# A change to a kernel

A Trainium2 kernel in raw Bass. Each change is traced through the code before it is run; then its result is given, and at the end why.

## The inputs

From the reference program:

~~~python
kernel_name = 'mk_adaln_d1_jaxref_r8_2eb056'
~~~

The reference program's inputs, by name, type and shape:

~~~text
L0_attn_x: float32 [2, 1024, 128]
L0_attn_W_dq: float32 [128, 32]
L0_attn_W_uq: float32 [32, 128]
L0_attn_W_dkv: float32 [128, 32]
L0_attn_W_uk: float32 [32, 128]
L0_attn_W_uv: float32 [32, 128]
L0_attn_W_o: float32 [128, 128]
L0_ffn_Wr1: float32 [128, 32]
L0_ffn_br1: float32 [32]
L0_ffn_Wr2: float32 [32, 8]
L0_ffn_br2: float32 [8]
L0_ffn_Ws1: float32 [128, 512]
L0_ffn_bs1: float32 [512]
L0_ffn_Ws2: float32 [512, 128]
L0_ffn_bs2: float32 [128]
L0_ffn_We1: float32 [8, 128, 512]
L0_ffn_be1: float32 [8, 512]
L0_ffn_We2: float32 [8, 512, 128]
L0_ffn_be2: float32 [8, 128]
L0_c: float32 [2, 128]
L0_wmod: float32 [128, 768]
~~~

## The kernel

This version passes the check below. Parts that the changes do not touch are left out, as marked.

~~~python
from contextlib import ExitStack
import concourse.bass as bass
from concourse import mybir
ALU = mybir.AluOpType
ACT = mybir.ActivationFunctionType
AX_X = mybir.AxisListType.X
F32 = mybir.dt.float32
BF16 = mybir.dt.bfloat16
U32 = mybir.dt.uint32
I32 = mybir.dt.int32
P = 128
LOWEST = -3.0e38
ONES2 = 1.0019378662109375
EPS = 1e-5
HQ = 4
DK = 8
VW = 32
CROSS = 72
HALF = 512
QW = HQ * HALF
NBUF = 5
def max_units():
    out = []
    for c in range(2):
        for i in range(4 * c, 4 * c + 4):
            w = P * (i - 4 * c + 1)
            n = HALF // w if w < 384 else 1
            if c:
                out += [(c, i, h, 1, 0, HALF, False, 0) for h in range(HQ)]
            out += [(c, i, h, n, HALF * c, w, True, c) for h in range(0, HQ, n)]
    return out
def score_units():
    out = []
    for c in range(2):
        for j in range(4 * c + 4):
# ... lines 36 to 38 left out
            out += [(c, j, h, n, q0, w, P * j == q0) for h in range(0, HQ, n)]
# ... lines 40 to 83 left out
def attention_order(tasks):
# ... lines 85 to 129 left out
    order += [("begin", 0, 0), ("half", 3, 0), ("half", 3, 1), ("first", 0, 0), UPS[0], UPS[1]]
    for i in range(ROUTED):
# ... lines 132 to 134 left out
        if i in LISTS:
            order += [("list", LISTS[i][0], part) for part in LISTS[i][1]]
# ... lines 137 to 144 left out
def unit_banks(units, turned_out):
    last_of, held, prior = {}, [], []
    last, chain, ring = False, 0, 0
    after = units.index(turned_out)
    lent = None
    for a, (kind, t, k) in enumerate(units):
        last = last or kind == "half"
# ... lines 152 to 170 left out
def adaln_layer(nc, x, cT, wmod, wdqT, wdkvT, wuq, wuk, wuv, wo, wr1, br1, wr2, br2,
                ws1, ws2, bs2, we1, we2, be2, b1T, out):
    B, S, C = x.shape
    assert (B, S, C) == (2, 1024, 128)
    NT = B * S // P
# ... lines 176 to 178 left out
    NQ = 16 // HQ
# ... lines 180 to 208 left out
    with ExitStack() as ctx:
# ... lines 210 to 236 left out
        after = sb("after", [P, HQ, P], BF16)
# ... lines 238 to 253 left out
        eps = sb("eps", [P, NT], F32)
        hT = sb("hT", [P, NT * P], F32)
        parts = sb("parts", [P, 2, 3, NT * P], BF16)
        valt = sb("valt", [P, NT, C], F32)
        S3 = sb("S3", [P, 3, 2, HQ * S], BF16)
        vb = sb("vb", [P, 2, 8, HQ, VW], F32)
        pr = sb("pr", [P, NBUF, HQ, HALF], F32)
        mxp = sb("mxp", [P, 2, 2, HQ, 4], F32)
        negm = sb("negm", [P, 2, HQ * 4], F32)
        negr = sb("negr", [P, 2, HQ * 4], F32)
        neg3 = sb("neg3", [P, 2, 3, HQ * 4], BF16)
        negT = sb("negT", [3 * HQ * 4, 2, P], BF16)
        osb = sb("osb", [P, 2, 512], F32)
        r1 = osb
        rden = sb("rden", [P, 2, 4, HQ], F32)
        attn = sb("attn", [P, NT, C], F32)
        xn = attn
        raw = [attn[:, 4 * k:4 * k + 4, :].rearrange("p n c -> p (n c)") for k in (2, 3)] + [
            hT[:, HALF * k:HALF * k + HALF] for k in range(2)]
        gsgn, gabs = (raw[k].rearrange("p (k b c) -> p k b c", k=2, b=B) for k in range(2))
        ones3 = pr[0:3, NBUF - 1, 0, 0:HALF // 2].bitcast(BF16)
        aT = [hT[:, 1024:1536], hT[:, 1536:2048], hT[:, 1536:2048], osb[:, 0, :]]
        sT = [[pr[:, c, f, :] for f in range(NF)] for c in range(4)]
        weights = S3[:, 0:2, :, :].rearrange("p s a n -> p (s a n)").bitcast(F32).rearrange("p (e n) -> p e n", e=NE)
        free = parts[:, :, :, :].rearrange("p a b n -> p (a b n)")
        yk = free[:, 0:4 * NT * C].bitcast(F32).rearrange("p (n k c) -> p n k c", k=2, c=C)
        late = S3[:, 2, :, :].rearrange("p a n -> p (a n)").bitcast(F32)
        acc = late[:, 0:NT * C].rearrange("p (n c) -> p n c", c=C)
        yst = late[:, 2048:2048 + ROWS * C].rearrange("p (n c) -> p n c", c=C)
        xrow = sb("xrow", [P, XR, ROWW], F32)
        xTg = sb("xTg", [P, 2, C], F32)
        yout = attn
        junk = valt[:, :, :].rearrange("p n c -> p (n c)")[:, 0:(NE + SPARE) * ROWW].rearrange("p (r c) -> p r c", c=ROWW)
        junki = junk.bitcast(I32)
        rowsk = free[:, 0:2 * 16 * ROWW].bitcast(F32).rearrange("p (g n k c) -> p g n k c", g=2, n=4, k=2)
        rowski = free[:, 0:2 * 16 * ROWW].bitcast(I32).rearrange("p (g n k c) -> p g n k c", g=2, n=4, k=2)
        wcur = vb[:, :, :, :, :].rearrange("p a j h c -> p a (j h c)")
        hid = pr[:, 4, 0:2, :]
        h2T = hT
        r1T = free[0:33, 8192:8192 + 2 * NT * P].bitcast(F32)
        rowm = free[:, 6400:6400 + 4 * B * C].bitcast(F32).rearrange("p (k b c) -> p k b c", k=2, b=B)
        lg = sb("lg", [P, NT, NE], F32)
        gt = sb("gt", [P, NT, NE], F32)
        pg = sb("pg", [P, NT, 2], F32)
        gsm = sb("gsm", [P, NT], F32)
        top = sb("top", [P, NT, 8], F32)
        topi = sb("topi", [P, NT, 8], U32)
        topf = sb("topf", [P, NT, 2], F32)
        tw = sb("tw", [P, NT, 2], F32)
        sel = sb("sel", [P, 4, 2, 4, NE], F32)
        chosen = sb("chosen", [P, 5 * NE], BF16)
        upper = sb("upper", [P, P], BF16)
        ones = sb("ones", [P, P], BF16)
        carry = sb("carry", [P, NE], F32)
        place = sb("place", [P, 4, NE], F32)
        place1 = sb("place1", [P, 2, 4, NE], F32)
        rowi = sb("rowi", [P, 4, 2, 4], I32)
        at_e = sb("at_e", [P, NE + 1], F32)
        upto = sb("upto", [P, NE, NE], F32)
        numt = sb("numt", [P, max(TILES)], F32)
        full_e = sb("full_e", [P, NE], F32)
        more_e = sb("more_e", [P, NE], F32)
        below = sb("below", [P, NE, NE], F32)
        ends_e = sb("ends_e", [P, NE], F32)
        gap_e = sb("gap_e", [P, NE], F32)
        took_e = sb("took_e", [P, NE], F32)
        past = sb("past", [P, max(TILES), NE], F32)
        pastw = sb("pastw", [P, max(TILES), NE], F32)
        tile_e = sb("tile_e", [P, max(TILES)], F32)
        tile_q = sb("tile_q", [P, max(TILES)], F32)
        tile_i = sb("tile_i", [P, ROUTED], I32)
        tile_r = sb("tile_r", [P, ROUTED], I32)
        rowz = sb("rowz", [P, NE], I32)
        idle = sb("idle", [P, 256], F32)
        bcur = sb("bcur", [P, FREE, NF], F32)
        turned = sb("turned", [P, 2], F32)
        sh_up = sb("sh_up", [P, FF], F32)
        sh_dn = sb("sh_dn", [P, NF, C], F32)
        NH = HQ * NQ
        kd = nc.dram_tensor("k_parts", [B, NQ, DK, 3, HQ + 1, S], BF16, kind="Internal").ap()
# ... lines 334 to 340 stand in the diff
            shift_ready yk_in0 yk_in1 yk_in2 yk_in3 bg_ready chosen_ready rowmod_ready h2_ready
            xt_ready xt_done up_w down_w hid_ready y_done
            const_ready pad_ready chain_v chain_p chain_a cs_ready csb_ready comp_ready wqkv_ready mod_ready mod_done r1b_ready ones_ready
            var_ready std_ready xn_ready xT_ready hT_ready qk_ready hi_ready r1_ready mid_ready lo_ready
            v_ready v_done aux_ready aux_free negm_ready neg3_ready score_ready exp_done
            vb_ready pv_done o_done var2_ready
            xn2_ready gx_ready up_ready dn_ready acc_done y_ready wog_ready
            act_free rowm_ready gs_ready""".split()
        s = {n: sem(n) for n in names}
        x_in = [s[f"x_in{k}"] for k in range(4)]
        parts_out = [s["parts_out0"], s["parts_out1"]]
        s_in = [s[f"s_in{k}"] for k in range(3)]
        rows_in = [s[f"rows_in{k}"] for k in range(XR)]
        sent = [s[f"sent{k}"] for k in range(4)]
        y_stored = [s[f"y_stored{k}"] for k in range(ROWS)]
        yk_in = [s[f"yk_in{k}"] for k in range(4)]
        block = ctx.enter_context(nc.Block())
        QK = [(b, kq, half) for b in range(B) for half in range(2) for kq in range(2)]
        done = lambda b, kq, half: QK.index((b, kq, half)) + 1
        qk_bank = [bank[2], oacc[:, 0, :], oacc[:, 1, :]]
        STATS = [slice(0, 4), slice(4, 8), slice(8, 16)]
        def freed(x):
            return (s["act_free"] if x in ON_ACT else s["aux_free"], FREED[x])
        def score_bank(g):
            return bank[(WIDE + (g - WIDE) % 4) % 3 if (g - WIDE) % 4 < 3 else 3] if g >= WIDE else bank[g % RING]
        def place_of(t):
            return (t + 1) % 3, t // NQ, t % NQ
        @block.sync
        def _(sp):
            xv = x.rearrange("b (n p) c -> p (b n) c", p=P)
            def load_x(g):
                sp.dma_start(x_sb[:, 4 * g:4 * g + 4, :], xv[:, 4 * g:4 * g + 4, :]).then_inc(x_in[g], 16)
            load_x(0)
            for dst, src in ((wd_sb[:, 0, :], wdqT), (wd_sb[:, 1, :], wdkvT), (wu_sb[:, 0, :], wuq),
                             (wu_sb[:, 1, :], wuk), (wu_sb[:, 2, :], wuv)):
                sp.dma_start(dst, src).then_inc(s["wq_in"], 16)
            for g in range(1, 4):
                load_x(g)
            sp.dma_start(wo_sb[:, :], wo).then_inc(s["wo_in"], 16)
            sp.wait_ge(s["ones_ready"], 1)
            for r3 in range(3):
                sp.dma_start(S3[CROSS:CROSS + 3, r3, 0, :].rearrange("r (m n) -> r m n", n=HALF),
                             ones3.unsqueeze(1).broadcast_to([3, HQ * S // HALF, HALF])).then_inc(s["ones_out"], 16)
            def store_first(half):
                cols = slice(HALF * half, HALF * half + HALF)
                for kq in range(2):
                    for part in range(3):
# ... lines 388 to 394 stand in the diff
                    sp.wait_ge((s["hi_ready"], s["mid_ready"], s["lo_ready"])[part], done(b, 0, 1))
                    sp.dma_start(kd[b, u0:NQ, :, part, 0:HQ, :].rearrange("u d h n -> (u d) h n"),
                                 parts[DK * HQ * u0:P, 0, part, b * S:(b + 1) * S]).then_inc(parts_out[b], 16)
                for part in range(3):
                    sp.wait_ge((s["hi_ready"], s["mid_ready"], s["lo_ready"])[part], done(b, 1, 1))
                    for c in range(2):
                        cols = slice(b * S + HALF * c, b * S + HALF * c + HALF)
                        sp.dma_start(qd[b, c, part, u0:NQ, :, :, :].rearrange("u d h n -> (u d h) n"),
                                     parts[DK * HQ * u0:P, 1, part, cols]).then_inc(parts_out[b], 16)
            def load_k(t, cols, sem):
                r3, b, u = place_of(t)
                src = kd[b, u, :, :, 0:HQ, cols].rearrange("d a h n -> (d a) h n")
                for a in range(3):
                    sp.dma_start(S3[24 * a:24 * a + 24, r3, 0, :].rearrange("r (h n) -> r h n", h=HQ)[:, :, cols],
                                 src).then_inc(sem, 16)
            def load_q(t, c, sem):
                r3, b, u = place_of(t)
                for a in range(3):
                    src = qd[b, c, a, u].rearrange("d h n -> d (h n)")
                    sp.dma_start(S3[24 * a:24 * a + 24, r3, 1, QW * c:QW * c + QW],
                                 src.unsqueeze(1).broadcast_to([DK, 3, QW])).then_inc(sem, 16)
            def load(t):
                r3, b, _ = place_of(t)
                sp.wait_ge(parts_out[b], 16 * 9)
                if t >= 3:
                    sp.wait_ge(s["score_ready"], NU * (t - 2))
                load_k(t, slice(0, S), s_in[r3])
                for c in range(2):
                    load_q(t, c, s_in[r3])
            def neg_rows(t, c):
                r3, _, _ = place_of(t)
                sp.wait_ge(*freed(("turn", t, c)))
                sp.dma_start(S3[CROSS:CROSS + 3, r3, 1, QW * c:QW * c + QW].rearrange("r (s q) -> r s q", q=P),
                             negT[:, c, :]).then_inc(s["negrow"], 16)
            for c in range(2):
# ... lines 430 to 437 stand in the diff
            neg_rows(0, 1)
            load(2)
            sp.wait_ge(x_in[3], 16)
            for dst, src in ((wr1_sb[:, :], wr1), (br1_sb[:, :], br1), (wr2_sb[0:32, :], wr2),
                             (wr2_sb[32:33, :], br2),
                             (be2_sb[:, :, :], be2.unsqueeze(0).broadcast_to([P, NE, C])),
                             (bs2_sb[:, :], bs2.broadcast_to([P, C])),
                             (b1_sb[:, :], b1T), (sh_up[:, :], ws1),
                             (sh_dn[:, :, :], ws2.rearrange("(f p) c -> p f c", p=P))):
                sp.dma_start(dst, src).then_inc(s["w2_in"], 16)
            for t in range(1, T):
                for c in range(2):
                    neg_rows(t, c)
                    if t == 2 and c == 0:
                        store_parts(1)
                if t + 2 < T:
                    load(t + 2)
            sp.wait_ge(s["score_ready"], NU * (T - 1))
            sp.dma_start(weights[:, :, 0:FF], we1.rearrange("e c f -> c e f")).then_inc(s["ew_in"], 16)
            for f in range(NF):
                sp.dma_start(weights[:, :, FF + C * f:FF + C * f + C],
                             we2.rearrange("e (f p) c -> f p e c", p=P)[f]).then_inc(s["ew_in"], 16)
            def load_rows(i):
                phase = max(p for p in range(3) if FIRST_TILE[p] <= i)
                if i == FIRST_TILE[phase]:
                    sp.wait_ge(s["list_ready"], phase + 1)
                    for g in range((0, 2, 3)[phase], phase + 2):
                        sp.wait_ge(sent[g], 16 * 8)
                    if phase == 2:
                        sp.wait_ge(s["filled"], 16 * (NE + 1))
                if i >= XR:
                    sp.wait_ge(y_stored[(i - XR) % ROWS], 16 * ((i - XR) // ROWS + 1))
                at = sp.value_load(tile_r[0:1, i:i + 1], min_val=0, max_val=P * (NE * REGION + SPARE - 1))
                sp.dma_start(xrow[:, i % XR, :], xd[bass.ds(at, P), :]).then_inc(rows_in[i % XR], 16)
            sp.wait_ge(s["blank_ready"], 1)
            sp.dma_start(xd[NE * REGION * P:, :].rearrange("(d p) c -> p d c", p=P),
                         junk[:, NE:, :]).then_inc(s["filled"], 16)
            for i in range(FIRST_TILE[2]):
                load_rows(i)
            sp.wait_ge(s["rowz_ready"], 1)
            for e in range(NE):
                at = sp.value_load(rowz[0:1, e:e + 1], min_val=0, max_val=P * (NE * REGION - 1))
                sp.dma_start(xd[bass.ds(at, P), :], junk[:, e, :]).then_inc(s["filled"], 16)
            for i in range(FIRST_TILE[2], ROUTED):
                load_rows(i)
            for j in range(ROWS):
                sp.wait_ge(y_stored[j], 16 * len(range(j, ROUTED, ROWS)))
            for g in range(4):
                sp.dma_start(yk[:, 4 * g:4 * g + 4, :, :],
                             yd[0:2 * TOK, :].rearrange("(p n k) c -> p n k c", n=NT, k=2)[:, 4 * g:4 * g + 4, :, :]
                             ).then_inc(yk_in[g], 16)
            yv = out.rearrange("b (n p) c -> p (b n) c", p=P)
            for g in range(4):
                sp.wait_ge(s["y_ready"], g + 1)
                sp.dma_start(yv[:, 4 * g:4 * g + 4, :], yout[:, 4 * g:4 * g + 4, :]).then_inc(s["y_out"], 16)
            sp.wait_ge(s["y_out"], 64)
        @block.gpsimd
        def _(pool):
            link = [0]
            def chained(ins):
                link[0] += 1
                ins.then_inc(s["chain_p"], 1)
                pool.wait_ge(s["chain_p"], link[0])
            chained(pool.memset(ident[:, :], 0.0))
            chained(pool.affine_select(out=ident[:, :], in_=ident[:, :], compare_op=ALU.not_equal, fill=1.0,
                                       base=0, pattern=[[-1, P]], channel_multiplier=1))
            pool.tensor_copy(identb[:, :], ident[:, :]).then_inc(s["const_ready"], 1)
            chained(pool.memset(after[:, :, :], 0.0))
            pool.affine_select(out=after[:, :, :], in_=after[:, :, :], compare_op=ALU.is_ge, fill=LOWEST,
                               base=0, pattern=[[0, HQ], [1, P]], channel_multiplier=-1).then_inc(s["const_ready"], 1)
            chained(pool.memset(later[:, :], 0.0))
            pool.affine_select(out=later[:, HALF - P:HALF], in_=later[:, HALF - P:HALF], compare_op=ALU.is_ge,
                               fill=LOWEST, base=0, pattern=[[-1, P]], channel_multiplier=1).then_inc(s["const_ready"], 1)
            pool.memset(mxp[:, :, :, :, :], LOWEST).then_inc(s["const_ready"], 1)
            pool.iota(iota8[:, :], pattern=[[1, NE]], base=0, channel_multiplier=0,
                      allow_small_or_imprecise_dtypes=True).then_inc(s["const_ready"], 1)
            chained(pool.memset(ones3[:, :].bitcast(F32), ONES2))
            pool.sem_inc(s["ones_ready"], 1)
            pool.wait_ge(s["const_ready"], 5)
            def low(n, r):
                b, kq, half = QK[n]
                cols = slice(b * S + 512 * half, b * S + 512 * half + 512)
                pool.wait_ge(s["mid_ready"], n + 1)
                pool.tensor_tensor(parts[:, kq, 2, cols], r, parts[:, kq, 1, cols],
                                   ALU.subtract).then_inc(s["lo_ready"], 1)
                pool.wait_ge(s["lo_ready"], n + 1)
            def residue(n):
                b, kq, half = QK[n]
                cols = slice(b * S + 512 * half, b * S + 512 * half + 512)
                pool.wait_ge(*freed(("proj", n, 0)))
                pool.wait_ge(s["hi_ready"], n + 1)
                pool.tensor_tensor(raw[n % 4], raw[n % 4], parts[:, kq, 0, cols],
# ... lines 530 to 533 left out
            chained(pool.memset(vb[:, :, :, :, DK:DK + 1], 1.0))
# ... lines 535 to 559 left out
            def values(t):
                _, b, u = place_of(t)
# ... lines 562 to 567 left out
                src = valt[:, 8 * b:8 * b + 8, HQ * DK * u:HQ * DK * u + HQ * DK]
                pool.tensor_copy(vb[:, t % 2, :, :, 0:DK],
                                 src.rearrange("p j (h d) -> p j h d", h=HQ)).then_inc(s["vb_ready"], 1)
# ... lines 571 to 584 left out
            def scaled_rows(g):
# ... lines 586 to 592 left out
                chained(pool.tensor_tensor(own[:, :, 0, 0:C], xn[:, 4 * g:4 * g + 4, :],
                                           rowm[:, 1, g // 2:g // 2 + 1, :].broadcast_to([P, 4, C]), ALU.mult))
                pool.iota(rowski[:, g % 2, :, :, C], pattern=[[2, 4], [1, 2]], base=8 * g, channel_multiplier=2 * NT)
            def second_rows(g):
                own = rowsk[:, g % 2, :, :, :]
                chained(pool.tensor_tensor(own[:, :, 1, 0:C], own[:, :, 0, 0:C],
                                           rowm[:, 0, g // 2:g // 2 + 1, :].broadcast_to([P, 4, C]), ALU.add))
            def first_rows(g):
                own = rowsk[:, g % 2, :, :, :]
                pool.tensor_tensor(own[:, :, 0, 0:C], own[:, :, 0, 0:C],
                                   rowm[:, 0, g // 2:g // 2 + 1, :].broadcast_to([P, 4, C]), ALU.add).then_inc(s["h2_ready"], 1)
# ... lines 604 to 607 left out
            def add_bias(g):
                b = g // 2
                tiles = slice(4 * g, 4 * g + 4)
                pool.tensor_tensor(x_sb[:, tiles, :], x_sb[:, tiles, :],
                                   bg[:, b:b + 1, :].broadcast_to([P, 4, C]), ALU.add).then_inc(s["x3_ready"], 1)
# ... lines 613 to 657 left out
                            scaled_rows(g)
                        elif step == NORM_AT + 11:
                            second_rows(g)
                        elif step == NORM_AT + 13:
                            first_rows(g)
                        elif step == NORM_AT + 15:
                            add_bias(g)
                    norms = [(g, step + 1) for g, step in norms if step < NORM_AT + 15]
                    for n, step in split:
                        if step == RES_AT:
                            residue(n)
                        elif step == LOW_AT:
                            low(n, raw[n % 4])
                    split = [(n, step + 1) for n, step in split if step < LOW_AT]
                    at = NU * t + k
                    if sends and sends[0][0] <= at:
                        pool.wait_ge(s["score_ready"], at)
                        send(*sends.pop(0)[1])
                elif kind == "pf" and t < 2:
                    first = max([at + SEND_LAG] + [x[0] + SEND_EVERY for x in sends])
                    sends += [(first + SEND_EVERY * m, (t, m // 2, m % 2)) for m in range(8)]
                elif kind == "pf" and t == 2:
                    sends += [(0, (t, m // 2, m % 2)) for m in range(8)]
                elif kind == "pf":
                    for m in range(8):
                        send(t, m // 2, m % 2)
                    add_bias(t)
                elif kind == "tail":
                    for _ in range(min(2, len(sends))):
                        send(*sends.pop(0)[1])
                    scatter(t)
        @block.scalar
        def _(act):
            act.dma_start(cT_sb[:, :], cT).then_inc(s["c_in"], 16)
            act.dma_start(wmod_sb[:, 0:2 * C], wmod[:, 0:2 * C]).then_inc(s["wm_in0"], 16)
            act.dma_start(wmod_sb[:, 2 * C:], wmod[:, 2 * C:]).then_inc(s["wm_in1"], 16)
            act.wait_ge(s["c_in"], 16)
            act.activation(cs[:, :], cT_sb[:, :], ACT.Silu).then_inc(s["cs_ready"], 1)
            def root(k):
                ns = STATS[k]
                act.wait_ge(s["var_ready"], k + 1)
                act.activation(std[:, ns], var[:, ns], ACT.Sqrt).then_inc(s["std_ready"], 1)
            def h_out(g):
                act.wait_ge(s["xT_ready"], g + 1)
                if g == 0:
                    act.wait_ge(s["mod_done"], 1)
                act.activation(hT[:, 512 * g:512 * g + 512], bank[g % 2], ACT.Identity,
                               bias=modT[:, 0, g // 2:g // 2 + 1],
                               scale=scl[:, 0, g // 2:g // 2 + 1]).then_inc(s["hT_ready"], 1)
            def hi(n):
                b, kq, half = QK[n]
                if n < 4:
                    act.wait_ge(s["qk_ready"], n + 1)
                else:
                    act.wait_ge(*freed(("proj", n, 0)))
                act.activation(parts[:, kq, 0, b * S + 512 * half:b * S + 512 * half + 512],
                               qk_bank[n % 3] if n < 4 else raw[n % 4], ACT.Copy).then_inc(s["hi_ready"], 1)
            def mid(n):
                b, kq, half = QK[n]
                if n < 4:
                    act.wait_ge(s["r1_ready"], n + 1)
                else:
                    act.wait_ge(s["r1b_ready"], n - 3)
                act.activation(parts[:, kq, 1, b * S + 512 * half:b * S + 512 * half + 512], r1[:, n % 2, :] if n < 4 else raw[n % 4],
                               ACT.Copy).then_inc(s["mid_ready"], 1)
            def v_out(g):
                act.wait_ge(s["v_ready"], g + 1)
                act.activation(
                    valt[:, 4 * g:4 * g + 4, :], bank[g].rearrange("p (n c) -> p n c", n=4),
                    ACT.Copy).then_inc(s["v_done"], 1)
            root(0)
            h_out(0)
            root(1)
            hi(0)
            hi(1)
            mid(0)
            mid(1)
            h_out(1)
            root(2)
            hi(2)
# ... lines 738 to 743 stand in the diff
                act.activation(xn[:, n, :], x_sb[:, n, :], ACT.Identity, bias=shift[:, n:n + 1], scale=rst[:, n:n + 1]
                               ).then_inc(s["xn_ready"], 1)
# ... lines 746 to 751 stand in the diff
                c, j, h, n, q0, w, _ = SCORE[k]
                g = NU * t + k
                group = NG * t + GROUPS.index((c, j))
                if h == 0 and group >= NBUF:
                    act.wait_ge(s["pv_done"], group - NBUF + 1)
                act.wait_ge(s["score_ready"], g + 1)
                src = score_bank(g)[:, 0:n * w].rearrange("p (h n) -> p h n", h=n)
                at = q0 - HALF * c
                act.activation(pr[:, group % NBUF, h:h + n, at:at + w], src, ACT.Exp,
                               scale=float(DK) ** -0.5).then_inc(s["exp_done"], 1)
            def o_out(t, c):
                act.wait_ge(s["pv_done"], NG * t + LAST_GROUP[c] + 1)
                if t >= 1:
                    act.wait_ge(s["aux_ready"], PLACE["out", t - 1, c] + 1)
                for cols in ([slice(0, 256), slice(256, 512)] if (t, c) == (T - 1, 1) else [slice(0, 512)]):
                    act.activation(osb[:, c, cols], oacc[:, c, cols], ACT.Copy).then_inc(s["o_done"], 1)
            def raw_out(n, a):
                act.wait_ge(s["aux_ready"], a + 1)
                act.activation(raw[n % 4], unit[a], ACT.Copy).then_inc(s["act_free"], 1)
            def value_out(g, a):
                act.wait_ge(s["aux_ready"], a + 1)
                act.activation(valt[:, 4 * g:4 * g + 4, :], unit[a].rearrange("p (n c) -> p n c", n=4),
                               ACT.Copy).then_inc(s["act_free"], 1)
            def attn_turned(g, h, a):
                n, w = span(g, h)
                act.wait_ge(s["aux_ready"], a + 1)
                act.activation(aT[g][:, P * n - 512 * g:P * (n + w) - 512 * g], unit[a][:, 0:P * w],
                               ACT.Copy).then_inc(s["act_free"], 1)
            def hidden_turned(g, h, a):
                n, w = span(g, h)
                act.wait_ge(s["aux_ready"], a + 1)
                act.wait_ge(s["lo_ready"], 8)
                act.activation(h2T[:, P * n:P * (n + w)], unit[a][:, 0:P * w], ACT.Identity,
                               bias=modT[:, 3, g // 2:g // 2 + 1],
                               scale=scl[:, 1, g // 2:g // 2 + 1]).then_inc(s["act_free"], 1)
            def router_relu(g, h, a):
                n, w = span(g, h)
                act.wait_ge(s["aux_ready"], a + 1)
                act.wait_ge(s["pad_ready"], 1)
                act.activation(r1T[0:32, P * n:P * (n + w)], unit[a][0:32, 0:P * w], ACT.Relu,
                               bias=br1_sb[:, 0:1]).then_inc(s["act_free"], 1)
            shared_bias = b1_sb[:, NF * NE:NF * NE + NF]
            def up_silu(c, f, a):
                act.wait_ge(s["aux_ready"], a + 1)
                act.activation(sT[c][f], unit[a], ACT.Silu, bias=shared_bias[:, f:f + 1]).then_inc(s["act_free"], 1)
            def x_copy(i):
                act.wait_ge(s["xt_ready"], i + 1)
                act.activation(xTg[:, i % 2, :], mx[:, 1, 0:P], ACT.Copy).then_inc(s["xt_done"], 1)
            def silu_tile(i):
                act.wait_ge(s["up_ready"], i + 1)
                if i >= 2:
                    act.wait_ge(s["dn_ready"], i - 1)
                for f in range(NF):
                    ins = act.activation(hid[:, i % 2, P * f:P * f + P], sc[:, i % 2, P * f:P * f + P], ACT.Silu,
                                         bias=bcur[:, i % FREE, f:f + 1])
                ins.then_inc(s["hid_ready"], 1)
            weighed = []
            split = []
            for kind, t, k in ORDER:
                if kind == "score":
                    exps(t, k)
                    for n, step in split:
                        if step == HI_AT:
                            hi(n)
                        elif step == MID_AT:
                            mid(n)
                    split = [(n, step + 1) for n, step in split if step < MID_AT]
                    if weighed and weighed[0][0] <= NU * t + k:
                        o_out(*weighed.pop(0)[1])
                    at = NU * t + k
                elif kind == "proj":
                    raw_out(t, PLACE[kind, t, k])
                    split.append((t, 0))
                elif kind == "val":
                    value_out(t, PLACE[kind, t, k])
                elif kind == "weigh" and k in LAST_GROUP:
                    weighed.append((at + 1, (t, LAST_GROUP.index(k))))
                elif kind == "out" and weighed and weighed[0][1] == (t, k):
                    o_out(*weighed.pop(0)[1])
                elif (kind, t, k) in ON_ACT:
# ... lines 832 to 840 left out
                elif kind == "begin":
                    o_out(*weighed.pop(0)[1])
                    x_copy(0)
                    act.wait_ge(s["w2_in"], 16 * 9)
# ... lines 845 to 865 left out
        def _(dve):
# ... lines 867 to 894 left out
            def residue(n):
                b, kq, half = QK[n]
# ... lines 897 to 899 left out
                dve.tensor_tensor(r1[:, n % 2, :], qk_bank[n % 3],
                                  parts[:, kq, 0, b * S + 512 * half:b * S + 512 * half + 512],
# ... lines 902 to 931 left out
            def mod_out(a):
# ... lines 933 to 935 left out
                for b in range(B):
                    ins = dve.tensor_copy(csB[:, b, :], cs[:, b:b + 1].broadcast_to([P, P]))
                ins.then_inc(s["csb_ready"], 1)
            def gates_out(a):
# ... lines 940 to 948 left out
                dve.wait_ge(s["wo_in"], 16)
# ... lines 950 to 952 left out
                dve.wait_ge(s["w2_in"], 16 * 9)
                dve.tensor_tensor(bg[:, :, :], gB[:, 1, :, :], bs2_sb[:, :].unsqueeze(1).broadcast_to([P, B, C]),
# ... lines 955 to 972 left out
            def second_stats(g, part):
                if part == 0 or g == 3:
                    dve.wait_ge(*freed(("wo", g, part if g == 3 else 0)))
                for n in range(4 * g + 2 * part, 4 * g + 2 * part + 2):
# ... lines 977 to 1021 left out
            def best_index(g, part):
                for n in range(4 * g + 2 * part, 4 * g + 2 * part + 2):
# ... lines 1024 to 1046 left out
            def neg_out(t, c, a):
                dve.wait_ge(s["aux_ready"], a + 1)
                if t >= 1:
                    dve.wait_ge(s["negrow"], 16 * (2 * t + c - 1))
                dve.tensor_copy(negT[:, c, :], unit[a][0:3 * HQ * 4, 0:64].bitcast(BF16)).then_inc(s["aux_free"], 1)
# ... lines 1052 to 1055 left out
            def part_out(t, c, i, w, a):
                _, b, u = place_of(t)
                dve.wait_ge(s["aux_ready"], a + 1)
                ps = unit[a][:, 0:P * w].rearrange("p (i h c) -> p i h c", i=w, h=HQ)
                chained(dve.reciprocal(rden[:, c, i:i + w, :], ps[:, :, :, DK]))
                dst = attn[:, 8 * b + 4 * c + i:8 * b + 4 * c + i + w, HQ * DK * u:HQ * DK * u + HQ * DK]
                dve.tensor_tensor(dst.rearrange("p i (h c) -> p i h c", h=HQ), ps[:, :, :, 0:DK],
                                  rden[:, c, i:i + w, :].unsqueeze(3).broadcast_to([P, w, HQ, DK]),
                                  ALU.mult).then_inc(s["aux_free"], 1)
            def choose(g):
                ns = slice(4 * g, 4 * g + 4)
                chained(dve.tensor_copy(topf[:, ns, :], topi[:, ns, 0:2]))
                chained(dve.tensor_tensor(sel[:, g], iota8[:, :].unsqueeze(1).unsqueeze(1).broadcast_to([P, 2, 4, NE]),
                                          topf[:, ns, :].rearrange("p n k -> p k n").unsqueeze(3).broadcast_to([P, 2, 4, NE]),
# ... lines 1070 to 1072 left out
            def slots_of(g, a):
# ... lines 1074 to 1077 left out
                chained(dve.tensor_tensor(place[:, :, :], pfx[:, 0:4, :], carry[:, :].unsqueeze(1).broadcast_to([P, 4, NE]),
                                          ALU.add))
                dve.tensor_tensor(carry[:, :], carry[:, :], pfx[:, 4, :], ALU.add).then_inc(s["aux_free"], 1)
                chained(dve.tensor_tensor(place1[:, :, :, :], place[:, :, :].unsqueeze(1).broadcast_to([P, 2, 4, NE]), sel[:, g],
# ... lines 1082 to 1089 left out
            def tile_list(p, part):
                n, at = TILES[p], FIRST_TILE[p]
                if part == 0:
                    half = (1 - P) / (2 * P) if p < 2 else (P - 1) / (2 * P)
                    chained(dve.tensor_scalar(full_e[:, :], carry[:, :], 1.0 / P, half, ALU.mult, ALU.add))
# ... lines 1095 to 1097 left out
                elif part == 1:
                    chained(dve.tensor_tensor(below[:, :, :], more_e[:, :].unsqueeze(1).broadcast_to([P, NE, NE]),
                                              upto[:, :, :], ALU.mult))
                    chained(dve.tensor_reduce(ends_e[:, :], below[:, :, :], AX_X, ALU.add))
                    chained(dve.tensor_tensor(past[:, 0:n, :], numt[:, 0:n].unsqueeze(2).broadcast_to([P, n, NE]),
                                              ends_e[:, :].unsqueeze(1).broadcast_to([P, n, NE]), ALU.is_ge))
                elif part == 2:
                    chained(dve.tensor_tensor(pastw[:, 0:n, :], past[:, 0:n, :],
                                              gap_e[:, :].unsqueeze(1).broadcast_to([P, n, NE]), ALU.mult))
# ... lines 1107 to 1119 left out
            def shared_out(c, a):
                gate = gB[:, 1, c // 2:c // 2 + 1, :].broadcast_to([P, 4, C])
# ... lines 1122 to 1130 left out
            def up_copy(i):
                if i == 0:
                    dve.wait_ge(s["ew_in"], 16 * (NF + 1))
# ... lines 1134 to 1145 left out
            def y_out(i):
# ... lines 1147 to 1151 left out
            def gate_sums():
                chained(dve.tensor_tensor(gt[:, :, :], lg[:, :, :], top[:, :, 0:1].broadcast_to([P, NT, NE]), ALU.subtract))
# ... lines 1154 to 1158 left out
            for kind, t, k in ORDER:
# ... lines 1160 to 1233 left out
                elif kind == "half":
# ... lines 1235 to 1251 left out
                elif kind == "tail":
                    y_out(t)
# ... lines 1254 to 1263 left out
            for g in range(4):
                tiles = slice(4 * g, 4 * g + 4)
                gate = gB[:, 1, g // 2:g // 2 + 1, :].broadcast_to([P, 4, C])
# ... lines 1267 to 1274 left out
        def _(pe):
# ... lines 1276 to 1282 left out
            pe.wait_ge(s["wm_in0"], 16)
# ... lines 1284 to 1287 left out
            pe.wait_ge(s["wq_in"], 80)
# ... lines 1289 to 1300 left out
            def project_to(dst, n):
                b, kq, half = QK[n]
                return pe.matmul(dst, wqkv[:, 1 - kq, :], hT[:, b * S + 512 * half:b * S + 512 * half + 512],
# ... lines 1304 to 1341 left out
            def mod_late(a):
                pe.wait_ge(s["wm_in1"], 16)
# ... lines 1344 to 1356 left out
            def max_scores(t, k, a):
                c, i, h0, n, k0, w, diagonal, _ = MAXU[k]
                r3, _, _ = place_of(t)
# ... lines 1360 to 1363 left out
                if t == 0 and k in (0, LAST_MAX[0] + 1):
                    pe.wait_ge(s[f"first_in{c}"], 16 * 6)
                dst = unit[a]
                for m in range(n):
                    q = QW * (i // 4) + HALF * (h0 + m) + P * (i % 4)
                    kk = S * (h0 + m) + k0
                    ins = pe.matmul(dst[:, w * m:w * m + w], S3[0:CROSS, r3, 1, q:q + P],
                                    S3[0:CROSS, r3, 0, kk:kk + w], start=(m == 0), stop=True,
                                    skip_group_check=(m > 0))
                ins.then_inc(s["aux_ready"], 1)
            def turn_max(t, c, a):
                pe.wait_ge(s["neg3_ready"], 2 * t + c + 1)
                ring_free(a)
                pe.transpose(unit[a][0:3 * HQ * 4, 0:64].bitcast(BF16),
                             neg3[:, c, :, :].rearrange("p a c -> p (a c)"), identb[:, :]).then_inc(s["aux_ready"], 1)
            def score_unit(t, k):
                c, j, h0, n, q0, w, diagonal = SCORE[k]
                r3, _, _ = place_of(t)
# ... lines 1382 to 1386 left out
                if g == 0:
                    pe.wait_ge(s["ones_out"], 48)
                    pe.wait_ge(s["hT_ready"], 4)
                    pe.wait_ge(s["r1_ready"], 4)
                if k == FIRST_SCORE[c]:
                    pe.wait_ge(s["negrow"], 16 * (2 * t + c + 1))
                dst = score_bank(g)
                for m in range(n):
                    kk = S * (h0 + m) + P * j
                    q = QW * c + HALF * (h0 + m) + q0 - HALF * c
                    ins = pe.matmul(dst[:, w * m:w * m + w], S3[0:CROSS + 3, r3, 0, kk:kk + P],
                                    S3[0:CROSS + 3, r3, 1, q:q + w], start=(m == 0), stop=True,
# ... lines 1399 to 1403 left out
            def weigh(t, k):
# ... lines 1405 to 1414 left out
                for h in range(HQ):
# ... lines 1416 to 1439 left out
            def attn_turn(g, h, a):
                n, w = span(g, h)
                pe.wait_ge(*freed(("half", 3, h) if g == 3 else ("out", NQ * (g // 2) + NQ - 1, g % 2)))
# ... lines 1443 to 1464 left out
            def route(g, h, a):
                n, w = span(g, h)
                pe.wait_ge(s["w2_in"], 16 * 9)
# ... lines 1468 to 1536 left out
            def fill(dst, n):
                for _ in range(n):
                    pe.matmul(dst, identb[:, :], parts[:, 0, 0, 0:HALF], start=True, stop=True)
            pe.wait_ge(s["mod_done"], 1)
            pe.wait_ge(s["r1_ready"], 4)
            for kind, t, k in ORDER:
# ... lines 1543 to 1567 left out
                elif kind == "half":
# ... lines 1569 to 1599 left out
def kernel(**inputs):
# ... lines 1601 to 1608 left out
    by_dim = lambda v: v.reshape(v.shape[0], -1, HQ, DK).swapaxes(2, 3).reshape(v.shape)
    data = {
        "x": a["attn_x"], "cT": a["c"].T, "wmod": a["wmod"], "wdqT": a["attn_W_dq"].T, "wdkvT": a["attn_W_dkv"].T,
        "wuq": by_dim(a["attn_W_uq"]), "wuk": by_dim(a["attn_W_uk"]), "wuv": a["attn_W_uv"], "wo": a["attn_W_o"],
        "wr1": a["ffn_Wr1"], "br1": a["ffn_br1"].reshape(-1, 1), "wr2": a["ffn_Wr2"], "br2": row(a["ffn_br2"]),
        "ws1": a["ffn_Ws1"], "ws2": a["ffn_Ws2"], "bs2": row(a["ffn_bs2"]), "we1": a["ffn_We1"], "we2": a["ffn_We2"],
        "be2": a["ffn_be2"], "b1T": biases.transpose(2, 0, 1).reshape(128, -1),
# ... lines 1616 to 1626 left out
~~~

## The check

Each version is built for the chip and then run in the instruction-level simulator with its race detector on. The run must end, and the outputs must be finite and agree with the reference within bounds. A version can fail by a data race, a semaphore race, a deadlock, NaN or inf, wrong values, a read of memory that it has not written, or a refusal by the build. The simulator fills memory that was never written with NaN and refuses most reads of bytes that still belong to an earlier tile. The race detector takes semaphore waits and drains, with what follows from them, as order. Queue order serves between TensorE's matmuls and transposes, except in the row-tile case below; on another engine it does not order a compute instruction's write after an earlier compute instruction's read, whatever the distance. It also counts as data races, when nothing orders them, two engines on one PSUM bank and 32-partition quadrant, reads included; two matmuls from different row tiles of one tiling mode into one bank and quadrant; and two Pool instructions in which different Q7 cores both read or both write the same 16 partitions, the cores being counted from each operand's start partition. A wait on an engine's compute instruction covers its earlier compute instructions. Most reads of SBUF or PSUM bytes last written under another tensor's name are refused, padding included.

## Change 1, to the kernel above

~~~diff
--- before.py
+++ after.py
@@ -334,7 +334,7 @@
         qd = nc.dram_tensor("q_parts", [B, 2, 3, NQ, DK, HQ, HALF], BF16, kind="Internal").ap()
         xd = nc.dram_tensor("slot_rows", [(NE * REGION + SPARE) * P, ROWW], F32, kind="Internal").ap()
         yd = nc.dram_tensor("token_results", [2 * TOK + (NE + SPARE) * P, C], F32, kind="Internal").ap()
-        names = """x_in0 x_in1 x_in2 x_in3 c_in wm_in0 wm_in1 wq_in wo_in w2_in k_out q_out parts_out0 parts_out1 ones_out first_in0 first_in1 s_in0 s_in1 s_in2 negrow y_out ew_in
+        names = """x_in0 x_in1 x_in2 x_in3 c_in wm_in0 wm_in1 wq_in wo_in w2_in k_out q_out q_out1 parts_out0 parts_out1 ones_out first_in0 first_in1 s_in0 s_in1 s_in2 negrow y_out ew_in
             rows_in0 rows_in1 rows_in2 rows_in3 rows_in4 rows_in5 rows_in6 rows_in7 rows_in8 rows_in9 rows_in10 rows_in11 rows_in12 rows_in13 rows_in14 rows_in15
             y_stored0 y_stored1 y_stored2 y_stored3 y_stored4 y_stored5 y_stored6 y_stored7 y_stored8 y_stored9 y_stored10 y_stored11 y_stored12 y_stored13 y_stored14 y_stored15 y0_ready
             blank_ready filled rowz_ready x3_ready sent0 sent1 sent2 sent3 rowi_ready list_ready tile_ready
@@ -388,7 +388,8 @@
                         sp.wait_ge((s["hi_ready"], s["mid_ready"], s["lo_ready"])[part], done(0, kq, half))
                         dst = qd[0, half, part, 0] if kq else kd[0, 0, :, part, 0:HQ, cols]
                         sp.dma_start(dst,
-                                     parts[0:HQ * DK, kq, part, cols]).then_inc(s[("k_out", "q_out")[kq]], 16)
+                                     parts[0:HQ * DK, kq, part, cols]
+                                     ).then_inc(s[("q_out1" if half else "q_out") if kq else "k_out"], 16)
             def store_parts(b):
                 u0 = 0 if b else 1
                 for part in range(3):
@@ -430,8 +431,6 @@
                 store_first(c)
                 sp.wait_ge(s["k_out"], 48 * c + 48)
                 load_k(0, slice(HALF * c, HALF * c + HALF), s[f"first_in{c}"])
-                sp.wait_ge(s["q_out"], 48 * c + 48)
-                load_q(0, c, s[f"first_in{c}"])
             store_parts(0)
             neg_rows(0, 0)
             load(1)
@@ -738,6 +737,13 @@
             hi(3)
             mid(2)
             mid(3)
+            def first_q(c):
+                act.wait_ge(s[("q_out", "q_out1")[c]], 48)
+                for a in range(3):
+                    src = qd[0, c, a, 0].rearrange("d h n -> d (h n)")
+                    act.dma_start(S3[24 * a:24 * a + 24, place_of(0)[0], 1, QW * c:QW * c + QW],
+                                  src.unsqueeze(1).broadcast_to([DK, 3, QW])).then_inc(s[f"first_in{c}"], 16)
+            first_q(0)
             v_out(0)
             v_out(1)
             def normalise(n):
@@ -746,6 +752,7 @@
             act.wait_ge(s["shift_ready"], 1)
             for n in range(8, 16):
                 normalise(n)
+            first_q(1)
             h_out(2)
             h_out(3)
             def exps(t, k):
~~~

### Trace

1. The diff, in order.
 - Names: adds semaphore `q_out1`.
 - `store_first`: the half-1 q stores (three DMAs into `qd[0, 1, part, 0]`) now increment `q_out1`. Half 0 keeps `q_out`, and the k stores keep `k_out`.
 - SP start loop: removes `sp.wait_ge(s["q_out"], 48 * c + 48)` and `load_q(0, c, s[f"first_in{c}"])`.
 - ScalarE: defines `first_q(c)`, which waits for 48 on `q_out` or `q_out1` and issues three DMAs from `qd[0, c, a, 0]` into `S3[24a:24a+24, 1, 1, QW*c:...]`, each adding 16 to `first_in{c}`. `first_q(0)` stands after `mid(3)`.
 - ScalarE: `first_q(1)` stands after `normalise(15)` and before `h_out(2)`.

2. Counts on the q stores. `store_first(0)` runs kq = 0, 1 and part = 0, 1, 2. For kq = 1 it issues three DMAs, so `q_out` ends at 48. `store_first(1)` gives `q_out1` 3 × 16 = 48. Could a half-1 completion fill a wait meant for half 0? SP may issue `store_first(1)` while ScalarE has not yet passed its first wait, so with one shared semaphore it could. Here the two halves have their own names, and each wait asks for the full total of its semaphore. The Trainium skill's page "DMA: Bandwidth & Descriptors" says that only the full count means all data landed, and 48 here is every engine of all three DMAs. The waits are exact.

3. `k_out` still has increments from both halves. SP issues the three half-0 k stores, waits for 48, loads k, and only then issues the half-1 stores, next waiting for 96. The removed q wait lay after the k wait, so no k increment can arrive ahead of the wait for 48.

4. `first_in{c}` now has two issuers. For c = 0, SP's `load_k` issues three DMAs (48) and ScalarE's `first_q(0)` three (48), total 96. The printed consumer is `pe.wait_ge(s[f"first_in{c}"], 16 * 6)` at `k in (0, LAST_MAX[0] + 1)`, that is 96. No partial value is awaited in the printed lines, so the order in which the two queues complete does not matter. Lines 1360 to 1363 are left out, though the wait itself is printed.

5. Source and destination of the new DMA. `place_of(0)` is `(1, 0, 0)`, so r3 = 1, b = 0, u = 0. The old `load_q(0, c, ...)` used `qd[b, c, a, u]`, now `qd[0, c, a, 0]`. The slice is [8, 4, 512], rearranged to [8, 2048] and broadcast to [8, 3, 2048], 24 rows' worth. The destination is 24 partitions by QW = 2048 bf16 columns. For a = 2 the rows are 48 to 72, below the ones and negative rows at 72 to 75. Both sides are bf16, so no cast arises, and a copy issued from ScalarE is HWDGE, legal for a plain copy. Repeats occur only on the source side. `place_of`, `S3`, `qd` and `QW` are defined before the block, and `DK` at the top.

6. Who writes those `qd` bytes? `store_first` writes `qd[0, half, part, 0]`. `store_parts(0)` has u0 = 1 and writes `qd[0, c, part, 1:NQ]`, disjoint. `store_parts(1)` writes b = 1. The read in `first_q` is therefore ordered by the semaphore on exactly its writers.

7. Which other accesses meet the destination? `load(1)` uses r3 = 2 and `load(2)` uses r3 = 0. `load(3)` has r3 = 4 % 3 = 1, after `sp.wait_ge(s["score_ready"], NU * (t - 2))` = NU. PE reaches those increments only past both `first_in` waits at 96, so the overwrite by SP follows the ScalarE DMA's completion. `neg_rows(0, c)` touches rows 72 to 75 only. The ones DMAs write plane 0, rows 72 to 75. No overlap stays open.

8. The removed SP wait also covered the reads of `parts` by the q stores. `parts` is reused later as `free` (`rowsk`, `rowm`, `r1T`, `yk`). Does an order survive? q store completes → ScalarE waits 48 → `first_q` DMA → `first_in{c}` at 96 → PE max units → scores and everything that waits on them. The chain runs through ScalarE in place of SP. Writers on ScalarE itself (`r1T`) have the direct wait. Pool and VectorE writers in the routed phase come behind PE products. In the first half of the kernel, the residues n = 4 to 7 write columns of b = 1, not these. The ordering is preserved.

9. Deadlock question for `first_q(0)`. It waits for stores guarded by hi, mid and lo at `done(0, 1, 0)` = 2. QK gives (0,0,0), (0,1,0), (0,0,1), (0,1,1) as 1 to 4. ScalarE has already issued `hi(0)` to `hi(3)` and `mid(0)` to `mid(3)`; `mid(3)` waits on `r1_ready` 4, so VectorE has passed all four residues. The stores also need Pool's `low(0)` and `low(1)`, which wait on `mid_ready`. SP must get past `ones_ready`, which Pool raises early. Pool's calls lie in lines 530 to 533, left out; whether Pool waits there on a ScalarE product such as `v_done` before `low` cannot be seen. The printed `low` itself has no such wait.

10. `first_q(1)` needs `lo_ready` 4 and SP past `k_out` 48 and `load_k`. Neither depends on `h_out(2)` or `h_out(3)`. Conversely, PE's max units of c = 1 wait on `first_in1`. Does ScalarE, before `first_q(1)`, wait on something behind those units? Before it stand `v_out(0)`, `v_out(1)` and `normalise(8..15)`, held by `v_ready` and `shift_ready`. `root(2)` is already past, so the statistics chain is a VectorE matter; the v matmuls need hT groups 0 and 1. The h_out waits on `xT_ready`, which could sit behind PE's ordered units, come after `first_q(1)`. PE and VectorE prologue lines are left out, but nothing printed closes a loop. SP's later `neg_rows(0, 0)` waits for PE, and it stands after both of SP's `load_k` calls.

11. Neighbours on ScalarE. `first_q(0)` reads no ScalarE output directly, and the DMA touches DRAM and S3 only, so the adjacent `mid(3)` and `v_out(0)` share no bytes. The same holds for `normalise(15)`, which writes `attn`. One extra semaphore is small.

12. Weighing. The riskiest new access is ScalarE's read of `qd[0, 1, a, 0]`, issued from another queue than its writer; `act.wait_ge(s[("q_out", "q_out1")[c]], 48)` closes it, with the split semaphore keeping the halves apart. The remaining doubt is a circular wait through left-out Pool or VectorE lines. The forecast is that the version passes.

Verdict before the run: it passes the check (chance of passing: 87 in 100).

### Result

The version passed the check.

## Why change 1 passed

A near version read memory that it had not written, or went out of bounds:

~~~text
RuntimeError: Attempt to read data for sbuf tensor S3 (id: 44) accessed memory that's uninitialized
~~~

From that version to this one:

~~~diff
--- before.py
+++ after.py
@@ -742,5 +742,5 @@
                 for a in range(3):
                     src = qd[0, c, a, 0].rearrange("d h n -> d (h n)")
-                    act.dma_start(S3[24 * a:24 * a + 24, 0, 1, QW * c:QW * c + QW],
+                    act.dma_start(S3[24 * a:24 * a + 24, place_of(0)[0], 1, QW * c:QW * c + QW],
                                   src.unsqueeze(1).broadcast_to([DK, 3, QW])).then_inc(s[f"first_in{c}"], 16)
             first_q(0)
~~~

The easiest place to break was the destination of the moved q load. The removed `load_q(0, c, ...)` took its slot from `place_of(t)`, and the new `first_q` must name it itself. `place_of(0)` is `(1, 0, 0)`, so head group 0 lives in slot 1. `load_k(0, ...)` fills plane 0 of slot 1, and PE's `max_scores` reads `S3[0:CROSS, r3, 1, q:q + P]` with r3 = 1. The line `act.dma_start(S3[24 * a:24 * a + 24, place_of(0)[0], 1, ...]` writes exactly those 72 rows.

The near version wrote slot 0. Its DMAs still raised `first_in{c}` to 96, so PE's wait passed, but rows 0 to 71 of plane 1 of slot 1 had no writer before the max matmuls read them. The message names `S3` as uninitialized; the reader is likely the first max matmul, since the message does not name the instruction. The rule is the check's, on reads of unwritten memory. The code decides the slot: a semaphore count proves that DMAs landed, not where. On a chip those matmuls would take stale bytes (not run).

Order holds too: `q_out` and `q_out1` each total 3 × 16 = 48, the full count that the DMA page asks for. One shared name could reach 48 with half-1 increments (not run).

The trace in hindsight. Step 5 decided it, with r3 = 1 computed from `place_of`; steps 2 and 4 recount correctly at 48 and 96. Step 8 is false in "the residues n = 4 to 7 write columns of b = 1": Pool's `residue` writes `raw[n % 4]` and only reads `parts`; for n from 4 `hi` reads `raw[n % 4]` before it, and `mid` and `low` read it after; it is `hi`, `mid` and `low` that write `parts` columns of b = 1. The conclusion about b = 0 columns stands. Steps 9 and 10 rested on left-out Pool, VectorE and PE lines, and step 7 on the left-out unit order. The pass settles their doubt about a circular wait in the simulator. Step 12 named the source read as riskiest, while the near version broke at the destination slot.

To carry over. When a DMA load moves to another queue and its helper is rewritten in place, compute the destination slot and compare it with the slot that the consumer reads, because the completion count is met whichever slot the data lands in. Then check the waits: it is enough that each asks for the full total of a semaphore raised only by its own stores, or, as with `k_out` here, for the total of the stores issued so far, with the next stores on it issued only after the wait.
